# A change to a kernel

A Trainium2 kernel in raw Bass. Each change is traced through the code before it is run; then its result is given, and at the end why.

## The inputs

From the reference program:

~~~python
kernel_name = 'mk_adj_resnorm_d4_adj_r2_c228e2'
~~~

The reference program's inputs, by name, type and shape:

~~~text
x: float32 [4096, 64]
adj: int32 [4096, 4096]
L0_gnn_entity_embs: float32 [4096, 64]
L0_gnn_W: float32 [64, 64]
L0_gnn_a: float32 [128, 1]
L1_gnn_W: float32 [64, 64]
L1_gnn_a: float32 [128, 1]
L2_gnn_a: float32 [128, 1]
L3_gnn_a: float32 [128, 1]
~~~

## The kernel

This version passes the check below. Parts that the changes do not touch are left out, as marked.

~~~python
import math
from contextlib import ExitStack
import concourse.bass as bass
from concourse import mybir
ALU = mybir.AluOpType
ACT = mybir.ActivationFunctionType
AX = mybir.AxisListType
F32 = mybir.dt.float32
BF16 = mybir.dt.bfloat16
U8 = mybir.dt.uint8
I32 = mybir.dt.int32
U16 = mybir.dt.uint16
F8 = mybir.dt.float8e4
RMAX = bass.bass_isa.ReduceOp.max
P = 128
SLOPE = (0.2, 0.2, 0.01, 0.2)
# ... lines 17 to 20 left out
STEP_BY = 135
STEP = STEP_BY / 16
KS = 64
LEVEL = 6.75
RANGE = KS * STEP
MAX_SQUARES = 1e8
GUARD = 33.0
TOP = 10.0
# ... lines 29 to 37 stand in the diff
LAGS = (7,) * 10 + (6,) * 4 + (5,) * 14 + (6, 6, 7, 7)
# ... lines 39 to 42 left out
def build(nc, x, adj, ent, W0, a0, W1, a1, a2, a3, out):
    N, F = x.shape
    NB = N // P
    SB = 4
    NS = NB // SB
    CW = SB * P
    F1 = F + 1
    RING = 4
    URING = 8
    CHUNK = 2048
    NCH = N // CHUNK
    LAYERS = 4
    HALF = N // 2
# ... lines 56 to 59 left out
    NT = NB // SB
    ctx = ExitStack()
    with ctx:
        def sb(name, shape, dt):
            return ctx.enter_context(nc.sbuf_tensor(name, shape, dt))
        def ps(name):
            return ctx.enter_context(nc.psum_tensor(name, [P, 512], F32))
        def sem(name):
            return ctx.enter_context(nc.semaphore(name))
        h = [sb("h0", [P, NB, F1], F32), sb("h1", [P, NB, F1], F32)]
        agg = sb("agg", [P, NB, F1], F32)
        tmp = sb("tmp", [P, NB, F1], F32)
        identf = sb("identf", [P, P], F32)
        negb = sb("negb", [P, P], BF16)
        onesf = sb("onesf", [P, P], F32)
        picks = sb("picks", [65, P], BF16)
        wmat = sb("wmat", [F, 2, F], F32)
        acol = sb("acol", [F, LAYERS, 2], F32)
        arep = sb("arep", [F, 2 * LAYERS, P], F32)
        wt = sb("wt", [F, 2, F], F32)
        wrow = sb("wrow", [P, LAYERS, 2, F], F32)
        E = sb("E", [F1, 2, F1], F32)
        colsum = sb("colsum", [F1, P], F32)
        meanrow = sb("meanrow", [P, F1], F32)
        scol = sb("scol", [P, NB], F32)
        dcol = sb("dcol", [P, NB], F32)
        ycol = sb("ycol", [P, NB], F32)
        st = sb("st", [P, 8, NB], F32)
        ext = sb("ext", [P, 4], F32)
        exta = sb("exta", [P, 4], F32)
        drow = sb("drow", [P, N], F32)
        nat = sb("nat", [P, 2, SB, N], BF16)
        ring = sb("ring", [P, 4 * SB * CW], F32)
        rmax = sb("rmax", [P, SB, NCH], F32)
        sm = sb("sm", [P, 8, SB], F32)
        diag = sb("diag", [P, 4, SB, P], F32)
        stg = sb("stg", [P, 2, NB, CW], U8)
        numF = sb("numF", [P, 2 * CW], F32)
        bins = sb("bins", [P, CW], BF16)
        both = sb("both", [KS, CW], BF16)
        fold = sb("fold", [P, F], F32)
# ... lines 101 to 107 stand in the diff
        choice = sb("choice", [P, 1], I32)
        qcol = sb("qcol", [P, 2, NB], F32)
# ... lines 110 to 113 left out
        wcol = sb("wcol", [P, NB], F32)
        rcol = sb("rcol", [P, NB], F32)
        exps = ring[:, :].rearrange("p (r k i) -> p r k i", r=4, k=SB)
        U = ring[:, 0:4096].rearrange("p (r i) -> p r i", r=URING)
        junk = ring[:, 4096:5120].bitcast(BF16)
        xrow = ring[:, 5120:6144].rearrange("p (h i) -> p h i", h=2)
        s2hi = ring[0:65, 6144:6656].bitcast(BF16).rearrange("p (h i) -> p h i", h=2)
        s2r = ring[0:65, 6656:7168]
# ... lines 122 to 127 stand in the diff
        T = nat[:, 0].rearrange("p k j -> p (k j)").bitcast(F32).rearrange("p (t i) -> p t i", t=TR)
        VD = nat[:, 1, 2, 0:2048].bitcast(F32).rearrange("p (b f) -> p b f", f=32)
        IND = nat[:, 1, 2, 2048:4096].rearrange("p (b k) -> p b k", k=KS)
        N16 = [nat[:, 0, k].rearrange("p (q j) -> p q j", j=NB) for k in range(SB)]
# ... lines 132 to 138 stand in the diff
        mtile = [mring[u].rearrange("p (i k) -> p i k", k=SB) for u in range(MR)]
        Wp = [ps(f"Wp{i}") for i in range(RING)]
# ... lines 141 to 150 stand in the diff
        out_ready = sem("out_ready")
# ... lines 152 to 154 left out
        x_v = x.rearrange("(p b) f -> p b f", b=NB)
        ent_v = ent.rearrange("(p b) f -> p b f", b=NB)
# ... lines 157 to 159 left out
        path = {n: sem(n) for n in (
            "diag_d", "drow_mm", "drow_ok", "cs_mm", "cs_ok", "mr_mm", "mr_ok",
            "binned", "diag_ok", "rows_mm", "rows_ev", "rows_ok", "turned", "saved", "stored0", "stored1",
            "w_full", "u_full", "p_full", "acc_full", "numt_ok", "nat_mm", "agg_ok")}
        L = [path | {n: sem(f"{n}_{l}") for n in (
# ... lines 165 to 172 stand in the diff
            "choice", "recips", "summed", "scaled", "activated", "squared", "normed",
            "d_ready", "q_ready", "w_ready", "vw_ready", "s_ready", "r_ready", "diags", "row_mm", "row_ok",
# ... lines 175 to 185 left out
        def branch(eng, fast, general):
# ... lines 187 to 190 left out
            with eng.Else():
                if eng is not nc.sync:
                    eng.wait_ge(Z["go"], 1)
                    eng.drain()
# ... lines 195 to 207 stand in the diff
                    sp.sem_inc(S[f"stored{half}"], 16)
                with sp.Fori(0, N - 2 * CW + 1, 2 * CW) as i0:
                    for half in range(2):
                        sp.wait_ge(S["saved"], i0 + (half + 1) * CW)
                        sp.dma_start(mask_v[:, :, bass.ds(i0 + half * CW, CW)], stg[:, half]).then_inc(
# ... lines 213 to 220 left out
            def mask_load(n):
                g, t = n // NT, n % NT
                at = HALF * SB * (g % 2)
                sp.dma_start(mring[n % MR], mask_t[:, t, at:at + HALF * SB]).then_inc(C[f"mask{n % MR}"], 16)
            def fast():
                sp.wait_ge(Z["stored1"], 16 * NS // 2)
                sp.wait_ge(Z["y_full"], NB * NS)
                for n in range(2, STEPS * NT):
                    if n >= MR:
                        sp.wait_ge(C["tiles"], SB * (n - MR + 1))
                    mask_load(n)
            def others():
                for u in range(2):
                    sp.wait_ge(C[f"mask{u}"], 16)
# ... lines 235 to 241 stand in the diff
                    clear(l)
            for s in range(NS):
                sp.wait_ge(Z["evacuated"], 2 * SB * (s + 1))
                sp.dma_start(mask_t[:, :, CW * SB * s:CW * SB * (s + 1)],
                             M[s % 2].rearrange("p (t i) -> p t i", t=NT)).then_inc(Z[f"stored{s % 2}"], 16)
            sp.wait_ge(Z["stored0"], 16 * NS // 2)
            sp.wait_ge(Z["stored1"], 16 * (NS // 2 - 1))
# ... lines 249 to 253 left out
            for half in range(2):
                sp.wait_ge(C["half_out"], half + 1)
                b = slice(HB * half, HB * half + HB)
                sp.dma_start(out_v[:, b], h[dst(LAYERS - 1)][:, b, 0:F]).then_inc(out_ready, 16)
            sp.wait_ge(out_ready, 32)
        @block.gpsimd
# ... lines 260 to 274 stand in the diff
                    for k in range(SB):
# ... lines 276 to 279 left out
                with pool.Fori(1, NS // 2) as J:
                    pool.wait_ge(S["turned"], J * 2 * NB - NB)
# ... lines 282 to 288 left out
            def others():
                for l in range(LAYERS):
# ... lines 291 to 293 left out
                    if l + 1 < LAYERS:
                        pool.wait_ge(L[l]["go"], 1)
# ... lines 296 to 301 stand in the diff
                for k in range(SB):
                    pool.wait_ge(Z["turned"], 2 * (SB * s + k + 1))
                    adj_load(s + 1, k)
            pool.drain().then_inc(Z["left"], 1)
            branch(pool, lambda: None, others)
# ... lines 307 to 326 stand in the diff
                e = E[:, 1 if l == 1 else 0, :]
                for b in range(NB):
                    mm = nc.tensor.matmul(accp[0][0:F1, 0:P], V[:, b, :], onesf[:, :], start=(b == 0), stop=(b == NB - 1))
                mm.then_inc(S["cs_mm"], 1)
                pe.wait_ge(S["cs_ok"], 1)
                nc.tensor.matmul(accp[0][:, 0:F1], colsum[:, :], e, start=True, stop=True).then_inc(S["mr_mm"], 1)
            def row_product(m):
                pe.wait_ge(C["diags"], m + 1)
                if m >= 2:
                    pe.wait_ge(C["row_ok"], m - 1)
                nc.tensor.matmul(rowp[m % 2][:, :], onesf[:, :], diag[:, m % SB], start=True,
                                 stop=True).then_inc(C["row_mm"], 1)
            def tile(g, b):
# ... lines 340 to 344 left out
                for c in range(SB):
                    a = F * (c % 2)
                    mm = nc.tensor.matmul(Wp[2 * (g % 2) + c // 2][a:a + F, :], values[:, b, :],
                                          T[:, n % TR, CW * c:CW * c + CW], start=(b == 0), stop=(b == NB - 1))
                mm.then_inc(C["used"], 1)
            def natural(g):
                e = 1 if 1 + g // 2 == 1 else 0
                pe.wait_ge(C["num_ok"], 2 * g + 2)
                for c in range(SB):
# ... lines 354 to 357 left out
                    for k in range(SB):
                        at = CW * (c // 2) + P * k
                        mm = nc.tensor.matmul(accp[c % 2][:, F1 * k:F1 * k + F1],
                                              numF[a:a + F, at:at + P], EF[a:a + F, e, :], start=True, stop=True)
                    mm.then_inc(C["turned_mm"], 1)
            def fast():
# ... lines 364 to 370 stand in the diff
                            row_product(SB * (g + 1) + ROWS_AT.index(b))
# ... lines 372 to 380 left out
            def general(l):
                S = L[l]
                V = h[src(l)]
# ... lines 384 to 455 left out
                with pe.Fori(0, NS // 2 - 1) as J:
                    super_block(J * 2 + 1, 1)
# ... lines 458 to 469 stand in the diff
                    n = 2 * (SB * s + k) + m
                    if n >= 2:
                        pe.wait_ge(Z["evacuated"], n - 1)
                    for t in range(SB):
                        mm = nc.tensor.transpose(rowp[m][:, P * t:P * t + P], NW[k][:, SB * m + t, :], identf[:, :])
                    mm.then_inc(Z["turned"], 1)
            def count(s):
# ... lines 477 to 482 left out
                for b in range(NB):
                    a = KS * (b % 2)
                    mm = nc.tensor.matmul(accp[0][a:a + KS, :], IND[:, b, :], M8[s % 2][:, b // SB, :, b % SB],
                                          start=(b < 2), stop=(b >= NB - 2))
                mm.then_inc(Z["counted"], 1)
            def fold_bins(s):
# ... lines 489 to 491 left out
                nc.tensor.matmul(accp[1][0:KS, :], foldb[:, :], bins[:, :], start=True, stop=True).then_inc(
                    Z["folded"], 1)
            def levels(s):
                pe.wait_ge(Z["bins"], 2 * s + 2)
                nc.tensor.matmul(accp[0][:, :], onesb[:, :], both[:, :], start=True, stop=True).then_inc(
                    Z["levels"], 1)
            def sums0(s, t):
# ... lines 499 to 504 stand in the diff
                num, den = Wp[2 * (s % 2)], Wp[2 * (s % 2) + 1]
# ... lines 506 to 509 left out
                for k in range(SB):
                    mm = nc.tensor.matmul(den[32 * k:32 * k + 32, :], VD[:, SB * t + k, :], exps[:, n % 4, k, :],
                                          start=(t == 0), stop=(t == NT - 1))
                mm.then_inc(Z["t_used"], 1)
            def natural0(s):
                pe.wait_ge(Z["num_ok"], 2 * s + 2)
                bank = Wp[2 * (s % 2)]
                for k in range(SB):
                    nc.tensor.matmul(bank[:, F1 * k:F1 * k + F], numF[:, P * k:P * k + P], fold[:, :],
                                     start=True, stop=True)
                    mm = nc.tensor.matmul(bank[:, F1 * k + F:F1 * k + F1], numF[:, CW + P * k:CW + P * k + P],
# ... lines 521 to 556 stand in the diff
                nc.scalar.activation(colsum[:, :], accp[0][0:F1, 0:P], ACT.Copy).then_inc(S["cs_ok"], 1)
                act.wait_ge(S["mr_mm"], 1)
                nc.scalar.activation(meanrow[:, :], accp[0][:, 0:F1], ACT.Copy).then_inc(S["mr_ok"], 1)
# ... lines 560 to 636 left out
            def weights(f):
                column_weights(f)
                row_weights(f)
            def row(f, c):
                half, m = f % 2, SB * f + c
                act.wait_ge(C["row_mm"], m + 1)
                at = CW * (SB * half + c)
                nc.scalar.activation(drow[:, at:at + CW], rowp[m % 2][:, :], ACT.Copy).then_inc(C["row_ok"], 1)
            def prepare(f):
# ... lines 646 to 653 left out
                for c in range(SB):
                    for k in range(SB):
                        b = HB * half + SB * c + k
                        mm = nc.scalar.activation(diag[:, c, k, :], identf[:, :], ACT.Copy, scale=rcol[:, b:b + 1])
                    mm.then_inc(C["diags"], 1)
# ... lines 659 to 664 stand in the diff
                for l in range(LAYERS):
# ... lines 666 to 676 left out
            def general(l):
# ... lines 678 to 728 left out
                    super_block(J * 2 + 2, 0, J + 1)
# ... lines 730 to 746 stand in the diff
                    b = SB * t + k
# ... lines 748 to 753 stand in the diff
            def none_in_both(s):
                act.wait_ge(Z["folded"], s + 1)
                nc.scalar.activation(both[:, :], accp[1][0:KS, :], ACT.Exp, scale=100.0, bias=lev[0:KS, 0:1],
                                     accum_out=empty[:, s:s + 1]).then_inc(Z["bins"], 1)
            def sums_out(s):
                if s:
                    act.wait_ge(Z["nat_mm"], s)
                act.wait_ge(Z["t_used"], NT * (s + 1))
                for m in range(2):
                    nc.scalar.activation(numF[:, CW * m:CW * m + CW], Wp[2 * (s % 2) + m][:, :],
                                         ACT.Copy).then_inc(Z["num_ok"], 1)
            def natural_out(s):
                act.wait_ge(Z["nat_mm"], s + 1)
# ... lines 767 to 806 stand in the diff
        @block.vector
        def _(dve):
# ... lines 809 to 823 left out
            def rows_of(col, n):
                return col.unsqueeze(2).to_broadcast([P, n, F])
            def dots(l, t):
                node, col = ((h[res(l)], scol), (h[src(l)], dcol))[t]
                v.tensor_tensor(tmp[:, :, 0:F], node[:, :, 0:F],
                                wrow[:, l, t, :].unsqueeze(1).to_broadcast([P, NB, F]), ALU.mult)
                dve.drain()
                v.tensor_reduce(col[:, :], tmp[:, :, 0:F], AX.X, ALU.add)
                dve.drain()
            def column_scores(l):
# ... lines 834 to 836 left out
                dve.drain().then_inc(L[l]["ext_ready"], 1)
                v.tensor_scalar(ycol[:, :], dcol[:, :], -(1.0 - SLOPE[l]), None, ALU.mult)
            def row_scores_of(l):
# ... lines 840 to 908 stand in the diff
                v.tensor_reduce(bound[:, 1, :], tmp[:, 0:LAYERS - 1, 0:F], AX.X, ALU.add)
                dve.drain()
                v.tensor_scalar(bound[:, 2, :], bound[:, 1, :], 1e-30, None, ALU.add)
                dve.drain()
                rsqrt(bound[:, 3, :], bound[:, 2, :], bound[:, 4, :])
                v.scalar_tensor_tensor(out=bound[:, 0, :], in0=bound[:, 1, :], scalar=1.01 * F ** 0.5,
                                       in1=bound[:, 3, :], op0=ALU.mult, op1=ALU.mult)
                dve.drain()
                v.tensor_reduce(bound[:, 5, 0:1], bound[:, 0, :], AX.X, ALU.max)
                dve.drain()
# ... lines 919 to 1183 left out
            def leave(l):
                S = L[l]
                dve.wait_ge(S["agg_ok"], NS)
                dve.wait_ge(S["mr_ok"], 1)
# ... lines 1188 to 1193 stand in the diff
                    general(l)
# ... lines 1195 to 1198 left out
                        dve.drain()
# ... lines 1200 to 1214 stand in the diff
                    dve.wait_ge(Z["row_ok"], NT)
                cs = slice(CW * s, CW * s + CW)
# ... lines 1217 to 1219 left out
            def weights0(s, t):
                n = NT * s + t
                if t == 0:
                    dve.wait_ge(Z["evacuated"], 2 * SB * (s + 1))
                if n >= 4:
                    dve.wait_ge(Z["t_used"], n - 3)
                for k in range(SB):
                    b = SB * t + k
# ... lines 1228 to 1242 stand in the diff
                v.tensor_scalar(lev[:, 7:8], exta[:, 3:4], MAX_BOUND / MAX_SQUARES, None, ALU.mult)
                dve.wait_ge(Z["bins"], 2 * NS)
# ... lines 1245 to 1255 left out
            def next_rows():
# ... lines 1257 to 1259 left out
                for c in range(SB):
                    v.tensor_tensor(diag[:, c], identf[:, :].unsqueeze(1).to_broadcast([P, SB, P]),
                                    rcol[:, SB * c:SB * c + SB].unsqueeze(2).to_broadcast([P, SB, P]),
                                    ALU.mult).then_inc(C["diags"], 1)
                v.tensor_tensor(VW[1][:, B0, 0:F - 1], h[0][:, B0, 0:F - 1],
                                wcol[:, B0].unsqueeze(2).to_broadcast([P, HB, F - 1]), ALU.mult)
                v.tensor_copy(VW[1][:, B0, F - 1:F], wcol[:, B0].unsqueeze(2))
# ... lines 1267 to 1290 stand in the diff
                                    (invert, add_up, center, norm, columns, row_scores)[stage](0)
# ... lines 1292 to 1313 left out
~~~

## The check

Each version is built for the chip and then run in the instruction-level simulator with its race detector on. The run must end, and the outputs must be finite and agree with the reference within bounds. A version can fail by a data race, a semaphore race, a deadlock, NaN or inf, wrong values, a read of memory that it has not written, or a refusal by the build. The simulator fills memory that was never written with NaN and refuses most reads of bytes that still belong to an earlier tile.

## Change 1, to the kernel above

~~~diff
--- before.py
+++ after.py
@@ -29,9 +29,15 @@
 W_TOP = 60.0
 LOW = 120.0
 MASK = 64.0
-DVE_AT = ((1, 4, 8, 11, 13), (5, 10, 14, 16, 18), (5, 9, 13, 16, 18), (5, 8, 12, 15, 18))
-FIRST_AT = (((5, 4), 0), ((5, 7), 1), ((6, 4), 2), ((6, 5), 3), ((6, 7), 4), ((7, 0), 5), ((7, 2), 6), ((7, 7), 7))
-NEGATIVE_AT = (5, 6)
+DVE_AT = ((4, 6, 9, 12, 14), (5, 10, 14, 16, 18), (5, 9, 13, 16, 18), (5, 8, 12, 15, 18))
+FIRST_AT = (((4, 7), 0), ((5, 2), 1), ((5, 4), 2), ((5, 6), 3), ((6, 4), 4), ((6, 6), 5), ((7, 1), 7), ((7, 5), 6))
+NEGATIVE_AT = (5, 0)
+ROWS0_AT = (2, 3, 4, 5)
+TURN_FROM = (2, 0, -2)
+EMPTY_AFTER = (3, 2, 0)
+COUNT_AT = (5, 3, 1)
+NONE_AT = (7, 7, 5)
+BOTH_AT = (7, 7, 6)
 NATURAL_AT = 1
 ROWS_AT = (24, 25, 26, 27)
 TERMS_AT, PRODUCTS_AT, EVACUATE_AT, SPLIT_AT = 24, 28, 29, 29
@@ -101,7 +107,10 @@
         foldb = sb("foldb", [P, F], BF16)
         onesb = sb("onesb", [KS, P], BF16)
         pick4 = sb("pick4", [P, 1], F32)
-        steps_i = sb("steps_i", [P, KS], I32)
+        count_row = sb("count_row", [P, P], F32)
+        lane = sb("lane", [P, 32], F32)
+        base = sb("base", [P, 1], F32)
+        warep = sb("warep", [F, P], F32)
         steps = sb("steps", [P, KS], F32)
         empty = sb("empty", [KS, NS], F32)
         lev = sb("lev", [P, 8], F32)
@@ -122,6 +131,9 @@
         s2mid = ring[0:65, 7168:7424].bitcast(BF16)
         s2rows = ring[0:65, 7424:7936].bitcast(BF16).rearrange("p (h i) -> p h i", h=2)
         numT = numF[0:F1, 0:CW]
+        ent_t = ring[:, 4096:6144].rearrange("p (b f) -> p b f", f=F)
+        x_t = ring[:, 6144:8192].rearrange("p (b f) -> p b f", f=F)
+        xT = [diag[0:F, c].rearrange("p k j -> p (k j)") for c in range(SB)]
         VW = [nat[:, 1, k].bitcast(F32).rearrange("p (b f) -> p b f", f=F) for k in range(2)]
         MT = sb("MT", [F, 2 * F], F32)
         EF = sb("EF", [P, 2, F1], F32)
@@ -132,7 +144,7 @@
         N8 = [nat[:, 0, k].bitcast(U8).rearrange("p (q j) -> p q j", j=2 * NB)[:, :, 0:NB] for k in range(SB)]
         NW = [nat[:, 0, k].bitcast(F32).rearrange("p (q t) -> p t q", t=2 * NT) for k in range(SB)]
         M = [stg[:, m].rearrange("p b i -> p (b i)") for m in range(2)]
-        MW = [M[m].bitcast(I32).rearrange("p (t i) -> p t i", t=NT) for m in range(2)]
+        MW = [M[m].bitcast(U16).rearrange("p (t i) -> p t i", t=NT) for m in range(2)]
         MB = [M[m].rearrange("p (t i k) -> p t i k", t=NT, k=SB) for m in range(2)]
         M8 = [M[m].bitcast(F8).rearrange("p (t i k) -> p t i k", t=NT, k=SB) for m in range(2)]
         mring = [M[u // 2][:, HALF * SB * (u % 2):HALF * SB * (u % 2 + 1)] for u in range(MR)]
@@ -141,10 +153,10 @@
         rowp = [ps("rowp0"), ps("rowp1")]
         accp = [ps("accp0"), ps("accp1")]
         maskT = nc.dram_tensor("maskT", [P, NB * N], U8, kind="Internal").ap()
+        loaded0 = sem("loaded0")
         loaded = sem("loaded")
         entities_loaded = sem("entities_loaded")
         x_loaded = sem("x_loaded")
-        consts = sem("consts")
         setup_pe = sem("setup_pe")
         setup_dve = sem("setup_dve")
         hready = sem("hready")
@@ -165,8 +177,8 @@
             "ext_ready", "ext_all", "elu_in", "elu_out", "left", "go") + tuple(
                 f"landed{i}" for i in range(2 * SB))} for l in range(LAYERS)]
         Z = {n: sem("z_" + n) for n in (
-            "ext_ready", "ext_all", "squares", "squares_all", "iota", "zeroed", "w_ready", "sc_ready", "cols_ready",
-            "values_ready", "ind_ready", "diags", "row_mm", "row_ok", "binned", "turned", "evacuated", "counted",
+            "ext_ready", "ext_all", "squares", "squares_all", "zeroed", "w_ready", "lev_ready", "cols_ready",
+            "values_ready", "ind_ready", "x_kept", "warep_ok", "xt_mm", "xt_ok", "row_mm", "row_ok", "binned", "turned", "evacuated", "counted",
             "bins", "folded", "levels", "x_ok", "e_full", "t_used", "num_ok", "nat_mm", "agg_ok",
             "y_full", "stored0", "stored1", "adj0", "adj1", "adj2", "adj3", "left", "go", "x_again")}
         C = {n: sem(n) for n in (
@@ -195,13 +207,11 @@
                 general()
         @block.sync
         def _(sp):
-            sp.dma_start(wmat[:, 0, :], W0).then_inc(loaded, 16)
-            for l, a in enumerate((a0, a1, a2, a3)):
-                sp.dma_start(acol[:, l, :], a.rearrange("(t f) o -> f (t o)", t=2),
-                             allow_slow_non_contiguous=True).then_inc(loaded, 16)
-            sp.dma_start(wmat[:, 1, :], W1).then_inc(loaded, 16)
-            sp.dma_start(h[1][:, :, 0:F], ent_v).then_inc(entities_loaded, 16)
-            sp.dma_start(h[0][:, :, 0:F], x_v).then_inc(x_loaded, 16)
+            sp.dma_start(wmat[:, 0, :], W0).then_inc(loaded0, 16)
+            sp.dma_start(acol[:, 0, :], a0.rearrange("(t f) o -> f (t o)", t=2),
+                         allow_slow_non_contiguous=True).then_inc(loaded0, 16)
+            sp.dma_start(ent_t, ent_v).then_inc(entities_loaded, 16)
+            sp.dma_start(x_t, x_v).then_inc(x_loaded, 16)
             def general(l):
                 S = L[l]
                 for half in range(2):
@@ -235,7 +245,8 @@
                 sp.wait_ge(Z["stored1"], 16 * NS // 2)
                 sp.wait_ge(Z["left"], 4)
                 sp.dma_start(h[0][:, :, 0:F], x_v).then_inc(Z["x_again"], 16)
-                sp.wait_ge(Z["x_again"], 16)
+                sp.dma_start(h[1][:, :, 0:F], ent_v).then_inc(Z["x_again"], 16)
+                sp.wait_ge(Z["x_again"], 32)
                 sp.drain().then_inc(Z["go"], 1)
                 for l in range(LAYERS):
                     general(l)
@@ -260,15 +271,14 @@
         def _(pool):
             def adj_load(s, k):
                 pool.dma_start(nat[:, 0, k, :], adj_v[s * SB + k]).then_inc(Z[f"adj{k}"], 16)
-            for k in range(SB):
+            nc.gpsimd.memset(VD[:, :, :], 0.0).then_inc(Z["zeroed"], 1)
+            pool.wait_ge(loaded0, 32)
+            adj_load(0, 0)
+            pool.wait_ge(entities_loaded, 16)
+            adj_load(0, 1)
+            pool.wait_ge(x_loaded, 16)
+            for k in range(2, SB):
                 adj_load(0, k)
-            nc.gpsimd.memset(identf[:], 0.0).then_inc(consts, 1)
-            pool.wait_ge(consts, 1)
-            nc.gpsimd.affine_select(out=identf[:], in_=identf[:], compare_op=ALU.not_equal, fill=1.0, base=0,
-                                    pattern=[[-1, P]], channel_multiplier=1).then_inc(consts, 1)
-            nc.gpsimd.iota(steps_i[:, :], pattern=[[STEP_BY, KS]], base=0, channel_multiplier=0).then_inc(
-                Z["iota"], 1)
-            nc.gpsimd.memset(VD[:, :, :], 0.0).then_inc(Z["zeroed"], 1)
             def general(l):
                 S = L[l]
                 def load(s, half):
@@ -296,6 +306,7 @@
                         pool.drain()
             pool.wait_ge(Z["ext_ready"], 1)
             nc.gpsimd.partition_all_reduce(exta[:, 0:2], ext[:, 0:2], P, RMAX).then_inc(Z["ext_all"], 1)
+            nc.gpsimd.tensor_copy(h[0][:, :, 0:F], x_t).then_inc(Z["x_kept"], 1)
             pool.wait_ge(Z["squares"], 1)
             nc.gpsimd.partition_all_reduce(exta[:, 3:4], ext[:, 3:4], P, RMAX).then_inc(Z["squares_all"], 1)
             for s in range(NS - 1):
@@ -307,20 +318,13 @@
         @block.tensor
         def _(pe):
             pe.wait_ge(setup_dve, 1)
-            for m in range(2):
-                nc.tensor.matmul(rowp[0][0:F, F * m:F * m + F], wmat[:, m, :], identf[0:F, 0:F],
-                                 start=True, stop=True).then_inc(setup_pe, 1)
+            pe.wait_ge(loaded0, 32)
+            nc.tensor.matmul(Wp[3][0:F, 0:F], wmat[:, 0, :], identf[0:F, 0:F], start=True,
+                             stop=True).then_inc(setup_pe, 1)
             pe.wait_ge(setup_dve, 2)
-            for l in range(LAYERS):
-                for t in range(2):
-                    n = 2 * l + t
-                    rhs = wt[:, l, :] if l < 2 else identf[0:F, 0:F]
-                    mm = nc.tensor.matmul(rowp[1][:, F * n:F * n + F], arep[:, n, :], rhs, start=True, stop=True)
-            mm.then_inc(setup_pe, 1)
-            pe.wait_ge(setup_dve, 3)
-            for m in range(2):
-                nc.tensor.matmul(rowp[0][:, F * m:F * m + F], MT[:, :], wmat[:, 1, :] if m else identf[0:F, 0:F],
-                                 start=True, stop=True).then_inc(setup_pe, 1)
+            nc.tensor.matmul(Wp[2][:, 0:F], arep[:, 1, :], wt[:, 0, :], start=True, stop=True).then_inc(setup_pe, 1)
+            nc.tensor.matmul(Wp[3][0:F, P:2 * P], wt[:, 0, :], arep[:, 0, :], start=True, stop=True).then_inc(
+                setup_pe, 1)
             def colsums(l):
                 S = L[l]
                 V = h[src(l)]
@@ -364,7 +368,11 @@
                 pe.sem_inc(C["used"], TR)
                 for g in range(STEPS):
                     for b in range(NB):
+                        if b == 0 and g < 2:
+                            pe.wait_ge(Z["agg_ok"], NS - 1 + g)
                         tile(g, b)
+                        if g == 0 and b == 1:
+                            natural0(NS - 1)
                         if g and b == NATURAL_AT:
                             natural(g - 1)
                         if g + 2 < STEPS + 1 and b in ROWS_AT:
@@ -458,12 +466,38 @@
                     super_block(J * 2 + 2, 0)
                 super_block(NS - 1, 1, last=True)
                 natural(NS - 1, accp[0])
+            def turn_x(c):
+                if c == 0:
+                    pe.wait_ge(x_loaded, 16)
+                if c >= 2:
+                    pe.wait_ge(Z["xt_ok"], c - 1)
+                for k in range(SB):
+                    mm = nc.tensor.transpose(Wp[c % 2][0:F, P * k:P * k + P], x_t[:, SB * c + k, :], identf[:, :])
+                mm.then_inc(Z["xt_mm"], 1)
             def s_row(c):
-                pe.wait_ge(Z["diags"], c + 1)
+                if c == 0:
+                    pe.wait_ge(Z["warep_ok"], 1)
+                pe.wait_ge(Z["xt_ok"], c + 1)
                 if c >= 2:
                     pe.wait_ge(Z["row_ok"], c - 1)
-                nc.tensor.matmul(accp[c % 2][:, :], onesf[:, :], diag[:, c % SB], start=True, stop=True).then_inc(
+                nc.tensor.matmul(accp[c % 2][:, :], warep[:, :], xT[c % SB], start=True, stop=True).then_inc(
                     Z["row_mm"], 1)
+            def more_weights(part):
+                if part == 0:
+                    pe.wait_ge(loaded, 16 * 4)
+                    nc.tensor.matmul(Wp[3][0:F, 0:F], wmat[:, 1, :], identf[0:F, 0:F], start=True,
+                                     stop=True).then_inc(setup_pe, 1)
+                    return
+                pe.wait_ge(setup_dve, 3)
+                for l in range(1, LAYERS):
+                    for t in range(2):
+                        n = 2 * l + t
+                        nc.tensor.matmul(Wp[2][:, F * n:F * n + F], arep[:, n, :],
+                                         wt[:, 1, :] if l == 1 else identf[0:F, 0:F], start=True, stop=True)
+                for m in range(2):
+                    mm = nc.tensor.matmul(Wp[3][:, F * m:F * m + F], MT[:, :],
+                                          wmat[:, 1, :] if m else identf[0:F, 0:F], start=True, stop=True)
+                mm.then_inc(setup_pe, 1)
             def turn0(s, k):
                 pe.wait_ge(Z["binned"], SB * s + k + 1)
                 for m in range(2):
@@ -499,6 +533,8 @@
                 n = NT * s + t
                 if t == 0 and s == 0:
                     pe.wait_ge(Z["values_ready"], 1)
+                if t == 0 and s == 1:
+                    pe.wait_ge(setup_dve, 4)
                 if t == 0 and s >= 2:
                     pe.wait_ge(Z["agg_ok"], s - 1)
                 pe.wait_ge(Z["e_full"], SB * (n + 1))
@@ -521,36 +557,45 @@
                                           pick4[:, :], start=True, stop=True)
                 mm.then_inc(Z["nat_mm"], 1)
             def first():
+                for c in range(2):
+                    turn_x(c)
                 for k in range(SB):
+                    for c in (2 * k, 2 * k + 1):
+                        s_row(c)
+                        if c + 2 < NT:
+                            turn_x(c + 2)
                     turn0(0, k)
-                    for c in range(2):
-                        s_row(2 * k + c)
                 count(0)
                 fold_bins(0)
                 levels(0)
-                turns = {NT * s + k + (1, 0, -1, -2)[min(s, 3)]: (s + 1, k) for s in range(NS - 1) for k in range(SB)}
+                turns = {NT * s + k + TURN_FROM[min(s, 2)]: (s + 1, k) for s in range(NS - 1) for k in range(SB)}
                 for s in range(NS):
-                    more, late = s + 1 < NS, (3, 2, 0)[min(s, 2)]
+                    more, at = s + 1 < NS, COUNT_AT[min(s, 2)]
                     for t in range(NT):
                         if NT * s + t in turns:
                             turn0(*turns[NT * s + t])
                         sums0(s, t)
+                        if s == 0 and t in (1, 5):
+                            more_weights(t // 5)
                         if t == 2 and s:
                             natural0(s - 1)
-                        if more and t == 2 + late:
+                        if more and t == at:
                             count(s + 1)
-                        if more and t == 3 + late:
+                        if more and t == at + 1:
                             fold_bins(s + 1)
-                        if more and t == 4 + late:
+                        if more and t == at + 2:
                             levels(s + 1)
-                for m in range(SB):
-                    row_product(m)
-                natural0(NS - 1)
+                        if s == NS - 1 and t in ROWS0_AT:
+                            row_product(ROWS0_AT.index(t))
             first()
             pe.drain().then_inc(Z["left"], 1)
             branch(pe, fast, others)
         @block.scalar
         def _(act):
+            for l, a in ((1, a1), (2, a2), (3, a3)):
+                act.dma_start(acol[:, l, :], a.rearrange("(t f) o -> f (t o)", t=2),
+                              allow_slow_non_contiguous=True).then_inc(loaded, 16)
+            act.dma_start(wmat[:, 1, :], W1).then_inc(loaded, 16)
             def colsums(l):
                 S = L[l]
                 act.wait_ge(S["cs_mm"], 1)
@@ -659,6 +704,8 @@
                 for c in range(SB):
                     row(f, c)
             def fast():
+                sums_out(NS - 1)
+                natural_out(NS - 1)
                 for f in range(1, STEPS + 2):
                     close(f)
             def others():
@@ -730,17 +777,15 @@
                 super_block(NS - 1, 1, NS // 2 - 1, last=True)
                 sums(NS - 1, 1)
                 turned_sums(NS - 1, accp[0])
-            def s_diag(c):
+            def x_out(c):
+                act.wait_ge(Z["xt_mm"], c + 1)
                 if c >= SB:
                     act.wait_ge(Z["row_mm"], c - SB + 1)
-                for k in range(SB):
-                    b = SB * c + k
-                    mm = nc.scalar.activation(diag[:, c % SB, k, :], identf[:, :], ACT.Copy, scale=rcol[:, b:b + 1])
-                mm.then_inc(Z["diags"], 1)
+                nc.scalar.activation(xT[c % SB], Wp[c % 2][0:F, :], ACT.Copy).then_inc(Z["xt_ok"], 1)
             def s_row(c):
                 act.wait_ge(Z["row_mm"], c + 1)
-                nc.scalar.activation(drow[:, CW * c:CW * c + CW], accp[c % 2][:, :], ACT.Copy).then_inc(
-                    Z["row_ok"], 1)
+                nc.scalar.activation(drow[:, CW * c:CW * c + CW], accp[c % 2][:, :], ACT.Identity,
+                                     scale=1.0 - SLOPE[0], bias=lev[:, 1:2]).then_inc(Z["row_ok"], 1)
             def powers(s, t):
                 n = NT * s + t
                 for k in range(SB):
@@ -748,6 +793,15 @@
                     act.wait_ge(Z["y_full"], SB * n + k + 1)
                     e = nc.scalar.activation(exps[:, n % 4, k, :], exps[:, n % 4, k, :], ACT.Exp,
                                              scale=1.0 / MASK, bias=ycol[:, b:b + 1]).then_inc(Z["e_full"], 1)
+            def evacuate0(s, k):
+                if k == 0 and s >= 2:
+                    act.wait_ge(Z[f"stored{s % 2}"], 16 * (s // 2))
+                    act.wait_ge(Z["y_full"], NB * (s - 1))
+                for m in range(2):
+                    act.wait_ge(Z["turned"], 2 * (SB * s + k) + m + 1)
+                    nc.scalar.activation(MW[s % 2][:, SB * m:SB * m + SB, 2 * P * k:2 * P * k + 2 * P],
+                                         rowp[m][:, :].bitcast(U16).rearrange("p (t i) -> p t i", t=SB),
+                                         ACT.Copy).then_inc(Z["evacuated"], 1)
             def none_above(s):
                 act.wait_ge(Z["counted"], s + 1)
                 nc.scalar.activation(bins[:, :], accp[0][:, :], ACT.Exp, scale=-1.0).then_inc(Z["bins"], 1)
@@ -767,40 +821,46 @@
                 nc.scalar.activation(agg[:, SB * s:SB * s + SB, :], Wp[2 * (s % 2)][:, 0:SB * F1].rearrange(
                     "p (k f) -> p k f", k=SB), ACT.Copy).then_inc(Z["agg_ok"], 1)
             def first():
+                act.wait_ge(setup_pe, 3)
+                nc.scalar.activation(warep[:, :], Wp[3][0:F, P:2 * P], ACT.Copy).then_inc(Z["warep_ok"], 1)
                 act.wait_ge(entities_loaded, 16)
-                nc.scalar.activation(ring[:, 0:NB * F].rearrange("p (b f) -> p b f", f=F), h[1][:, :, 0:F],
+                nc.scalar.activation(ring[:, 0:NB * F].rearrange("p (b f) -> p b f", f=F), ent_t,
                                      ACT.Square, accum_out=ext[:, 3:4])
                 act.drain().then_inc(Z["squares"], 1)
-                act.wait_ge(Z["sc_ready"], 1)
+                for c in range(2):
+                    x_out(c)
+                act.wait_ge(Z["lev_ready"], 1)
                 nc.scalar.activation(wcol[:, :], dcol[:, :], ACT.Exp, scale=SLOPE[0],
                                      bias=lev[:, 3:4]).then_inc(Z["w_ready"], 1)
-                s_diag(0)
                 for c in range(NT):
-                    if c + 1 < NT:
-                        s_diag(c + 1)
                     s_row(c)
+                    if c + 2 < NT:
+                        x_out(c + 2)
+                    if c % 2:
+                        evacuate0(0, c // 2)
                 none_above(0)
                 none_in_both(0)
                 act.wait_ge(Z["cols_ready"], 1)
                 for s in range(NS):
-                    more = s + 1 < NS
+                    more, m = s + 1 < NS, min(s, 2)
                     for t in range(NT):
                         powers(s, t)
+                        if more and t - EMPTY_AFTER[m] in range(SB):
+                            evacuate0(s + 1, t - EMPTY_AFTER[m])
                         if t == 3 and s:
                             sums_out(s - 1)
                         if t == 5 and s:
                             natural_out(s - 1)
                         if s == NEGATIVE_AT[0] and t == NEGATIVE_AT[1]:
                             negative_exp(0)
-                        if more and t == (6 if s > 1 else 7):
+                        if more and t == NONE_AT[m]:
                             none_above(s + 1)
-                    if more:
-                        none_in_both(s + 1)
-                weights(0)
-                sums_out(NS - 1)
-                for c in range(SB):
-                    row(0, c)
-                natural_out(NS - 1)
+                        if more and t == BOTH_AT[m]:
+                            none_in_both(s + 1)
+                        if s == NS - 1 and t >= SB:
+                            row(0, t - SB)
+                    if s == NS - 2:
+                        weights(0)
             first()
             act.drain().then_inc(Z["left"], 1)
             branch(act, fast, others)
@@ -840,69 +900,75 @@
                 dots(l, 0)
                 dve.drain().then_inc(hready, 1)
             v.memset(onesf[:], 1.0)
+            for q in range(4):
+                v.memset(base[32 * q:32 * q + 32, :], 32.0 * q)
+            dve.drain()
+            v.tensor_tensor_scan(count_row[:, :], onesf[:, :], onesf[:, :], -1.0, ALU.mult, ALU.add)
+            dve.drain()
+            v.transpose(lane[:, :], count_row[:, 0:32])
+            dve.drain()
+            v.tensor_scalar(identf[:], count_row[:, :], base[:, 0:1], lane[:, 0:1], ALU.subtract, ALU.is_equal)
+            dve.drain().then_inc(setup_dve, 1)
             v.memset(eps[:], EPS)
             v.memset(onesb[:], LEVEL)
             v.memset(lev[:, 0:1], -200.0)
-            v.memset(picks[:], 0.0)
-            for b in range(2):
-                v.memset(h[b][:, :, F:F1], 1.0)
-            dve.drain()
-            for r in (0, 32, 64):
-                v.memset(picks[r:r + 1, :], 1.0)
-            dve.wait_ge(consts, 2)
-            v.tensor_scalar(negb[:], identf[:], -1.0, None, ALU.mult)
-            dve.wait_ge(loaded, 16 * 6)
-            for m in range(2):
-                v.tensor_copy(E[:, m, :], identf[0:F1, 0:F1])
-            dve.drain()
-            v.tensor_copy(E[0:F, 1, 0:F], wmat[:, 1, :])
+            v.tensor_scalar(steps[:, :], count_row[:, 0:KS], STEP, None, ALU.mult)
+            dve.wait_ge(loaded0, 32)
+            def replicate(n, to):
+                v.tensor_tensor(arep[:, n:to, :], onesf[0:F, :].unsqueeze(1).to_broadcast([F, to - n, P]),
+                                acol[:, :, :].rearrange("f l t -> f (l t)")[:, n:to].unsqueeze(2).to_broadcast(
+                                    [F, to - n, P]), ALU.mult)
+            replicate(0, 2)
+            dve.wait_ge(setup_pe, 1)
+            v.tensor_copy(wt[:, 0, :], Wp[3][0:F, 0:F])
             dve.drain().then_inc(setup_dve, 1)
+            v.tensor_tensor(fold[:, :], identf[:, 0:F], identf[:, F:P], ALU.add)
+            v.tensor_reduce(pick4[:, :], identf[:, :].rearrange("p (q r) -> p q r", r=32)[:, :, 0], AX.X, ALU.add)
             dve.wait_ge(setup_pe, 2)
-            v.tensor_copy(wt[:, :, :], rowp[0][0:F, 0:2 * F].rearrange("p (m f) -> p m f", m=2))
-            v.tensor_tensor(arep[:, :, :], onesf[0:F, :].unsqueeze(1).to_broadcast([F, 2 * LAYERS, P]),
-                            acol[:, :, :].rearrange("f l t -> f (l t)").unsqueeze(2).to_broadcast(
-                                [F, 2 * LAYERS, P]), ALU.mult)
-            dve.drain().then_inc(setup_dve, 1)
-            last = identf[0:F, F - 1:F]
-            for q in range(2):
-                v.tensor_scalar(MT[:, F * q:F * q + F - 1], identf[0:F, 0:F - 1], last, None, ALU.subtract)
-                v.memset(MT[:, F * q + F - 1:F * q + F], 0.0)
-            dve.drain().then_inc(setup_dve, 1)
-            dve.wait_ge(setup_pe, 3)
-            v.tensor_copy(wrow[:, :, :, :].rearrange("p l t f -> p (l t f)"), rowp[1][:, :])
+            v.tensor_copy(wrow[:, 0, 1, :], Wp[2][:, 0:F])
+            v.tensor_copy(foldb[:, :], fold[:, :])
             dve.drain()
             dve.wait_ge(entities_loaded, 16)
-            dots(0, 1)
+            v.tensor_tensor(tmp[:, :, 0:F], ent_t, wrow[:, 0, 1, :].unsqueeze(1).to_broadcast([P, NB, F]), ALU.mult)
+            dve.drain()
+            v.tensor_reduce(dcol[:, :], tmp[:, :, 0:F], AX.X, ALU.add)
+            dve.drain()
             v.tensor_reduce(ext[:, 0:1], dcol[:, :], AX.X, ALU.max)
             v.tensor_reduce(ext[:, 1:2], dcol[:, :], AX.X, ALU.min, negate=True)
             dve.drain().then_inc(Z["ext_ready"], 1)
-            dve.wait_ge(setup_pe, 5)
-            v.tensor_copy(EF[:, :, 0:F], rowp[0][:, 0:2 * F].rearrange("p (m f) -> p m f", m=2))
-            for m in range(2):
-                v.tensor_tensor(EF[:, m, F:F1], identf[:, F - 1:F], identf[:, P - 1:P], ALU.add)
-            v.tensor_tensor(fold[:, :], identf[:, 0:F], identf[:, F:P], ALU.add)
-            v.tensor_reduce(pick4[:, :], identf[:, :].rearrange("p (q r) -> p q r", r=32)[:, :, 0], AX.X, ALU.add)
-            dve.wait_ge(Z["iota"], 1)
-            v.tensor_scalar(steps[:, :], steps_i[:, :], 1.0 / 16, None, ALU.mult)
-            dve.drain()
-            v.tensor_copy(foldb[:, :], fold[:, :])
-            dve.wait_ge(x_loaded, 16)
-            dots(0, 0)
-            dve.wait_ge(Z["ext_all"], 1)
             BETA = 1.0 - SLOPE[0]
-            v.tensor_tensor(lev[:, 4:5], exta[:, 0:1], exta[:, 1:2], ALU.add)
-            v.tensor_scalar(lev[:, 1:2], exta[:, 0:1], BETA, TOP + LOW - GUARD, ALU.mult, ALU.add)
-            v.tensor_scalar(lev[:, 2:3], exta[:, 0:1], -BETA, -LOW, ALU.mult, ALU.add)
-            v.tensor_scalar(lev[:, 3:4], exta[:, 0:1], -SLOPE[0], W_TOP, ALU.mult, ALU.add)
-            dve.drain()
-            v.tensor_scalar(lev[:, 5:6], lev[:, 4:5], BETA, TOP + LOW - KS * LEVEL, ALU.mult, ALU.add)
-            v.tensor_scalar(rcol[:, :], scol[:, :], BETA, lev[:, 1:2], ALU.mult, ALU.add)
-            dve.drain().then_inc(Z["sc_ready"], 1)
-            v.tensor_scalar(ycol[:, :], dcol[:, :], BETA, lev[:, 2:3], ALU.mult, ALU.add)
-            dve.drain().then_inc(Z["cols_ready"], 1)
-            v.tensor_scalar(qcol[:, 1, :], ycol[:, :], -1.0, TOP - GUARD, ALU.mult, ALU.add)
-            v.tensor_scalar(qcol[:, 0, :], dcol[:, :], exta[:, 1:2], None, ALU.add)
-            dve.drain()
+            def constants():
+                dve.wait_ge(Z["ext_all"], 1)
+                v.tensor_tensor(lev[:, 4:5], exta[:, 0:1], exta[:, 1:2], ALU.add)
+                v.tensor_scalar(lev[:, 1:2], exta[:, 0:1], BETA, TOP + LOW - GUARD, ALU.mult, ALU.add)
+                v.tensor_scalar(lev[:, 2:3], exta[:, 0:1], -BETA, -LOW, ALU.mult, ALU.add)
+                v.tensor_scalar(lev[:, 3:4], exta[:, 0:1], -SLOPE[0], W_TOP, ALU.mult, ALU.add)
+                dve.drain().then_inc(Z["lev_ready"], 1)
+                v.tensor_scalar(lev[:, 5:6], lev[:, 4:5], BETA, TOP + LOW - KS * LEVEL, ALU.mult, ALU.add)
+                v.tensor_scalar(ycol[:, :], dcol[:, :], BETA, lev[:, 2:3], ALU.mult, ALU.add)
+                dve.drain().then_inc(Z["cols_ready"], 1)
+                v.tensor_scalar(qcol[:, 1, :], ycol[:, :], -1.0, TOP - GUARD, ALU.mult, ALU.add)
+                v.tensor_scalar(qcol[:, 0, :], dcol[:, :], exta[:, 1:2], None, ALU.add)
+                dve.drain()
+            def more_weights(part):
+                if part == 0:
+                    dve.wait_ge(loaded, 16 * 4)
+                    replicate(2, 2 * LAYERS)
+                    dve.wait_ge(setup_pe, 4)
+                    v.tensor_copy(wt[:, 1, :], Wp[3][0:F, 0:F])
+                    for q in range(2):
+                        v.tensor_scalar(MT[:, F * q:F * q + F - 1], identf[0:F, 0:F - 1], identf[0:F, F - 1:F], None,
+                                        ALU.subtract)
+                        v.memset(MT[:, F * q + F - 1:F * q + F], 0.0)
+                    dve.drain().then_inc(setup_dve, 1)
+                    return
+                dve.wait_ge(setup_pe, 5)
+                v.tensor_copy(wrow[:, 1:LAYERS, :, :].rearrange("p l t f -> p (l t f)"), Wp[2][:, 2 * F:2 * LAYERS * F])
+                v.tensor_copy(EF[:, :, 0:F], Wp[3][:, 0:2 * F].rearrange("p (m f) -> p m f", m=2))
+                for m in range(2):
+                    v.tensor_tensor(EF[:, m, F:F1], identf[:, F - 1:F], identf[:, P - 1:P], ALU.add)
+                dve.drain().then_inc(setup_dve, 1)
+                bound_rows()
             def bound_rows():
                 v.tensor_tensor(tmp[:, 0:LAYERS - 1, 0:F], wrow[:, 1:LAYERS, 1, :], wrow[:, 1:LAYERS, 1, :], ALU.mult)
                 dve.drain()
@@ -1188,6 +1254,17 @@
                 dve.drain().then_inc(S["left"], 1)
             def others():
                 v.memset(s2rows[:, :, :], 0.0)
+                v.memset(picks[:], 0.0)
+                for b in range(2):
+                    v.memset(h[b][:, :, F:F1], 1.0)
+                v.tensor_scalar(negb[:], identf[:], -1.0, None, ALU.mult)
+                for m in range(2):
+                    v.tensor_copy(E[:, m, :], identf[0:F1, 0:F1])
+                dve.drain()
+                for r in (0, 32, 64):
+                    v.memset(picks[r:r + 1, :], 1.0)
+                v.tensor_copy(E[0:F, 1, 0:F], wmat[:, 1, :])
+                dve.drain()
                 for l in range(LAYERS):
                     column_scores(l)
                     row_scores_of(l)
@@ -1200,15 +1277,6 @@
             def binarise0(s, k):
                 dve.wait_ge(Z[f"adj{k}"], 16 * (s + 1))
                 v.tensor_scalar(N8[k], N16[k], 0.0, MASK, ALU.is_gt, ALU.mult).then_inc(Z["binned"], 1)
-            def evacuate0(s, k):
-                if k == 0 and s >= 2:
-                    dve.wait_ge(Z[f"stored{s % 2}"], 16 * (s // 2))
-                    dve.wait_ge(Z["y_full"], NB * (s - 1))
-                for m in range(2):
-                    dve.wait_ge(Z["turned"], 2 * (SB * s + k) + m + 1)
-                    v.tensor_scalar(MW[s % 2][:, SB * m:SB * m + SB, P * k:P * k + P],
-                                    rowp[m][:, :].bitcast(I32).rearrange("p (t i) -> p t i", t=SB), 0, None,
-                                    ALU.logical_shift_right).then_inc(Z["evacuated"], 1)
             def guard_rows(s):
                 dve.wait_ge(Z["levels"], s + 1)
                 if s == 0:
@@ -1228,15 +1296,15 @@
                     v.scalar_tensor_tensor(out=exps[:, n % 4, k, :], in0=drow[:, CW * s:CW * s + CW],
                                            scalar=qcol[:, 1, b:b + 1], in1=MB[s % 2][:, t, :, k], op0=ALU.max,
                                            op1=ALU.mult).then_inc(Z["y_full"], 1)
-            def values0():
-                dve.wait_ge(Z["iota"], 1)
+            def thresholds():
                 v.tensor_tensor(IND[:, :, :], qcol[:, 0, :].unsqueeze(2).to_broadcast([P, NB, KS]),
                                 steps[:, :].unsqueeze(1).to_broadcast([P, NB, KS]), ALU.is_ge).then_inc(
                     Z["ind_ready"], 1)
+            def values0():
                 dve.wait_ge(Z["w_ready"], 1)
                 dve.wait_ge(Z["zeroed"], 1)
                 v.tensor_copy(VD[:, :, 0:1], wcol[:, :].unsqueeze(2))
-                v.tensor_tensor(VW[0][:, :, :], h[1][:, :, 0:F], rows_of(wcol[:, :], NB), ALU.mult)
+                v.tensor_tensor(VW[0][:, :, :], ent_t, rows_of(wcol[:, :], NB), ALU.mult)
                 dve.drain().then_inc(Z["values_ready"], 1)
             def choose():
                 dve.wait_ge(Z["squares_all"], 1)
@@ -1267,24 +1335,27 @@
                 dve.drain().then_inc(C["vw_ready"], 1)
             def first():
                 binarise0(0, 0)
-                for k in range(SB):
-                    if k + 1 < SB:
-                        binarise0(0, k + 1)
-                    evacuate0(0, k)
+                constants()
+                thresholds()
+                binarise0(0, 1)
                 values0()
+                binarise0(0, 2)
+                binarise0(0, 3)
                 guard_rows(0)
+                dve.wait_ge(Z["x_kept"], 1)
                 for s in range(NS):
                     for t in range(NT):
                         weights0(s, t)
-                        if s + 1 < NS and t < SB:
-                            binarise0(s + 1, t)
-                        late = 0 if s else 2
-                        if s + 1 < NS and t - 1 - late in range(SB):
-                            evacuate0(s + 1, t - 1 - late)
+                        if s == 0 and t in range(1, SB + 1):
+                            binarise0(1, t - 1)
+                        if s and s + 1 < NS and t < 2:
+                            binarise0(s + 1, t + 2)
+                        if s + 2 < NS and t >= NT - 2:
+                            binarise0(s + 2, t - NT + 2)
+                        if s == 0 and t in (5, 7):
+                            more_weights((t - 5) // 2)
                         if s + 1 < NS and t == NT - 1:
                             guard_rows(s + 1)
-                        if s == 0 and t == SB:
-                            bound_rows()
                         for at, stage in FIRST_AT:
                             if at == (s, t):
                                 if stage < 6:
~~~

### Trace

1. The diff in order.
 - Constants: DVE_AT, FIRST_AT and NEGATIVE_AT move; new schedule tuples.
 - Buffers: `steps_i` goes; `count_row`, `lane`, `base`, `warep` are new; `ent_t`, `x_t` alias ring 4096:8192; `xT` aliases `diag`; MW becomes U16.
 - Semaphores: `consts`, `iota`, `sc_ready`, `diags` go from their sets; `loaded0`, `lev_ready`, `x_kept`, `warep_ok`, `xt_mm`, `xt_ok` arrive.
 - SP: first loads to `loaded0`, `ent_t`, `x_t`; the fallback reloads h[0] and h[1].
 - Pool: identity and iota go; adjacency loads are gated; `x_t` is copied to h[0].
 - PE: setup moves to Wp[3], Wp[2]; `turn_x`, a new `s_row`, `more_weights`; natural0(NS-1) moves into fast.
 - ACT: four DMAs, `x_out`, `evacuate0`; sums_out and natural_out of the last block move to fast.
 - DVE: scan-built identity, `constants`, `more_weights`, `thresholds`, a new loop.

2. Sizes. CW=512, NB*CW in `stg` and the [P,NB] layouts, with `ent_t` of 2048 floats at F=64, give NB=32, N=4096, NS=8, NT=8. `exps` is 4 slots of 2048 floats over ring 0:8192, so slot 2 is 4096:6144 (`ent_t`) and slot 3 is 6144:8192 (`x_t`). Growth per partition is 128+32+1+128 floats less 64, near 0.9 KiB.

3. Does `weights0` overwrite `ent_t` or `x_t` before their readers? DVE writes slot 2 at n=2. Readers of `ent_t` are ACT Square, DVE dots and `values0`. The DVE readers precede in its queue with `dve.drain()`. Square is followed by `act.drain().then_inc(Z["squares"])`; DVE's first loop waits come through `guard_rows(0)` on `levels`, which follows folding, which follows `none_above(0)` on ACT after that drain. Ordered. Slot 3 readers: `turn_x` on PE, all before `levels(0)`, and the Pool copy, closed by `dve.wait_ge(Z["x_kept"], 1)`. Square writes ring 0:2048, slot 0, also before its drain. These close.

4. Who writes h[0] and h[1] afterwards? Pool copies x to h[0][:, :, 0:F]. h[1] is no longer loaded; `values0` reads `ent_t`, and the fallback reloads both with `wait_ge(Z["x_again"], 32)`. The ones column h[b][:, :, F:F1] is now set only in `others`; the fast path printed slices 0:F-1 and F-1:F of VW, not column F. Fallback `E`, `picks`, `negb` are written in `others` before `column_scores`, whose drain increments `ext_ready`.

5. Identity. Scan: state = 1*state + 1 from -1, giving 0..127. `transpose(lane, count_row[:, 0:32])` transposes 32x32 blocks, so lane[32q+r, c] = r. `identf = (count - base) == lane` gives j-32q == r, thus j == p. Correct, and `base` memsets start at partitions 0, 32, 64, 96. `steps = count*STEP` equals k*135/16. Correct. The drain precedes setup_dve=1, met by PE.

6. Setup counts. DVE setup_dve: 1 identity, 2 after wt[0] with arep 0:2, 3 `more_weights(0)`, 4 `more_weights(1)`. PE setup_pe: 1, 2, 3, then 4 in part 0, 5 in part 1. DVE waits 1, 2, 4, 5; ACT waits 3. PE's part 0 waits `loaded` 64: three acol and wmat[:, 1], four DMAs from ACT. Full sums agree.
 The first DVE `dve.wait_ge(setup_pe, 2)` reads Wp[2] while PE then writes Wp[3]: different banks. DVE's read of Wp[3] for wt[0] precedes setup_dve 2, after which PE writes Wp[3] again. ACT reads Wp[3] for `warep` after 3.

7. `warep` = W0 a_row replicated: lhsT wt[0] = W0 transposed [F', F], rhs arep 0 gives W0·a. Then `s_row` contracts F over `warep` [F,P] and `xT` [F,512]: s in every row. ACT adds scale 0.8 and bias lev[:,1:2], as rcol did. `xT` uses columns SB*c+k by P, the same order as the diag version.

8. Banks of `turn_x`: Wp[0], Wp[1]. turn_x(c+2) waits xt_ok ≥ c+1: c=2 waits 1, evacuated Wp[0]. ACT x_out(4) waits row_mm ≥ 1 before overwriting xT[0]. ACT x_out 0,1 are before lev_ready; then s_row(0), x_out(2), s_row(1), x_out(3), evacuate0(0,0). PE: turn 0,1; s_row0, turn2, s_row1, turn3, turn0(0,0). turn0(0,1) needs evacuated ≥1, 2, and s_row(2) needs xt_ok 3 and row_ok 1. PE s_row(4) in k=2 follows turn0(0,1), which needs binned 2 and evacuated from evacuate0(0,0), which ACT issues after x_out(3). No cycle.
 DVE: binarise0(0,1) follows `constants` and `thresholds`, and `values0` waits w_ready, from ACT after lev_ready; no dependence on PE's later work. Closes. `accp` after s_row: count(0) writes accp[0], last read by ACT s_row(6); ACT's evacuate0(0,3), after it in the queue, precedes what count must wait on (lines 477 to 482 are left out).

9. Wp[2] and Wp[3] with sums0. s=0 uses Wp[0], Wp[1]; `more_weights` uses Wp[2], Wp[3] at t=1 and t=5; sums0(1,0) waits setup_dve 4. DVE issues part 0 at t=5, after weights0(0,5), and part 1 at t=7. PE after sums0(0,5) waits setup_dve 3. DVE weights0(0,6), n=6, needs t_used 3; DVE part 0 needs setup_pe 4, issued at PE t=1. Fine. DVE part 1 at t=7 needs weights0(0,7): t_used 4, and setup_pe 5, issued after sums0(0,5). No cycle. ACT powers do not wait on it directly.

10. The U16 evacuation: does ACT Copy keep the bits? Transposed words hold four bytes of 0 or 64 taken from an fp32 view; each U16 is 0, 64, 16384 or 16448, exact through fp32. Source PSUM reads may be any dtype; SBUF output U16. Words: 2*P columns per k. MW[s][:, t, 256k:256k+256] matches 128 words. Correct.

11. Evacuation and binarise order. N8/N16 slots: adj_load(s+1,k) waits turned 2*(SB*s+k+1). DVE binarise0(2,0) at s=0, t=6,7 then s=1, t=0,1 for k=2,3; block 1 is done at s=0, t=1..4. Turns for s=0: n=0+k+2 → block 1 at t=2..5; s=1: n=8+k → block 2; s≥2: 8s+k-2. binarise0(3,0) at s=1, t=6 matches turn at n=14.
 ACT evacuate s=0: t=3..6; s=1: t=2..5; s≥2: t=0..3. count at 5, 3, 1: at s=0, PE's count(1) at t=5 follows turn0(1,3) issued before sums0(0,5). It needs evacuated(1,3), ACT t=6, after powers(0,6), needing y_full for n=6. DVE weights0(0,6) needs t_used 3. But DVE reaches n=6 only after `more_weights(0)`, satisfied by PE t=1. Fine. s=1: turn0(2,3) at t=3, evacuated at ACT t=5, needing t_used for n=13-4 =9, whereas PE has issued sums0 through n=11. Fine. s≥2: count at t=1, turn at k=3 is t=1; ACT evacuates at t=3 and DVE needs n=8s+3, t_used up to 8s. PE has issued 8s+1. Fine.

12. ACT waits in evacuate0(s+1) for `stored` and y_full ≥ NB*s (block s+1 → NB*s): at s=2,t=0, block 3 waits y_full 64, blocks 0 and 1. PE reading M8 of block 1 in count(1) precedes through levels(1), guard_rows(1). Closed. `none_above(s+1)` at t=7, 7, 5 and both 7, 7, 6: bins feeds PE fold at t=6, 4, 2. s=0: PE fold at t=6 waits ACT t=7's none_above, after powers(0,7), y_full n=7 needing t_used 4, but DVE reaches weights0(0,7) with t_used 4; then part 1 waits setup_pe 5 from PE t=5, issued after sums0(0,5), before count. Closes. s=1: fold at t=4 waits ACT t=7: weights0(1,7), n=15 needs t_used 12, i.e. sums0(1,3) done; PE issued through 1,3 before count (t=3), then sums0(1,4) before fold. Passes. s=2: fold at t=2 (after n=8s+2) needs ACT t=5: DVE n=8s+5 needs t_used 8s+2; has 8s+3. levels at t=3 after sums 8s+3 needs bins from ACT t=6, DVE n=8s+6, t_used 8s+3; fine.

13. natural0(s-1) at t=2: PE waits num_ok from sums_out at ACT t=3, after powers(s,3), DVE n=8s+3. PE has issued 8s+2. At s≥2 sums0(s,0) waits agg_ok s-1, from natural_out(s-2) at t=5 of the prior block. Fine.

14. End. row(0,·) at s=7, t≥4 writes drow[:, 0:2048] (half 0); block 7's weights0 reads drow 3584:4096, and blocks 0..3 are past. `weights(0)` after s=6 writes wcol, rcol; `next_rows` writes diag from rcol, whose stage must land before row_product at t=2..5. FIRST_AT stage 7 is at (7,1) and stage 6 at (7,5). Its dispatch and negative_exp lie in partly left-out lines. ACT waits in weights(0) need DVE stages up to 5, which sit at (6,6). ACT issues weights(0) after powers(6,7). If a stage 7 waits on it at (7,1), ACT needs only DVE's earlier work. row_product m=0 needs diags; rowp free after evacuate of block 7. wcol rewritten by ACT while VD/VW[0] were already copied. No cycle.
 rowp: row_product(0) has no wait on `evacuated` 64 for m<2, but count(7) waits on the evacuations earlier in PE order (lines left out), and levels likewise.

15. Fast: PE tile(0,0) waits agg_ok 7, then natural0(7) needs num_ok 16 from ACT sums_out, then tile(1,0) waits agg_ok 8. tile(0,·) uses Wp[0], Wp[1]; block 7 used Wp[2], Wp[3]. T is nat[:, 0], free by then. Fallback `others` skips block 7, harmless since it recomputes. numF writes by fast's sums_out wait nat_mm 7. Closes.

16. Weighing. The riskiest access is slot 3 over `x_t`, closed by `x_kept`. The other exposure is the interleaving of stages in block 7 with unprinted waits. The printed counts agree, so a pass is forecast.

Verdict before the run: it passes the check (chance of passing: 70 in 100).

### Result

The version failed with a data race.

~~~text
RaceCondition: Single-core race (core 0)
READ(fold) without proper synchronization with prior op WRITE(fold) which is DVE instruction #15, but this READ is only synchronized with DVE instructions through #14.
Prior Instruction I-14288 : DVE TensorTensor out=[dt.float32@fold_set:[[64, 128], [1, 64]]] in=[dt.float32@identf_set:[[128, 128], [1, 64]], dt.float32@identf_set+64:[[128, 128], [1, 64]]] op=AluOpType.add 
Current Instruction I-14292 : DVE TensorCopy out=[dt.bfloat16@foldb_set:[[64, 128], [1, 64]]] in=[dt.float32@fold_set:[[64, 128], [1, 64]]] 
~~~

## Trying a fix

The message has DVE instruction #15, the TensorTensor that adds the two halves of `identf` into `fold`, read back by the TensorCopy into `foldb` while only instructions through #14 are known complete. In the changed setup, `fold` is written after the drain that raises `setup_dve` to 2. The `pick4` reduction, `dve.wait_ge(setup_pe, 2)` and the `wrow` copy follow. That wait counts PE work which does not depend on `fold`, and queue order on DVE is no completion. Before the change a `dve.drain()` stood between the two lines; the change moved the `foldb` copy up before the next drain. A repair has to put a drain between them. The drain after the `wrow` copy already exists, so placing the `foldb` copy behind it suffices. Among the other printed setup read-backs, those of `base`, `count_row`, `lane`, `identf`, `wrow` and `qcol` each have a drain.

~~~diff
--- before.py
+++ after.py
@@ -927,6 +927,6 @@
             dve.wait_ge(setup_pe, 2)
             v.tensor_copy(wrow[:, 0, 1, :], Wp[2][:, 0:F])
+            dve.drain()
             v.tensor_copy(foldb[:, :], fold[:, :])
-            dve.drain()
             dve.wait_ge(entities_loaded, 16)
             v.tensor_tensor(tmp[:, :, 0:F], ent_t, wrow[:, 0, 1, :].unsqueeze(1).to_broadcast([P, NB, F]), ALU.mult)
~~~

The drain now completes `fold`, `pick4` and `wrow` before `foldb` reads `fold`. The copy itself is completed by the drains around `dcol`, well before PE uses `foldb` in `fold_bins(0)`. No semaphore count or buffer size changes. The remaining risk is a second fault that this early race hid, chiefly in left-out stages that might still read `scol`, `rcol` or `h[1]` from the old setup, or in the order of `FIRST_AT`. The printed waits otherwise agree. Chance of passing: 72 in 100.

The patched version failed with a data race.

~~~text
RaceCondition: Single-core race (core 0)
READ(qcol) without proper synchronization with prior op WRITE(qcol) which is Activation instruction #347, but this READ is only synchronized with Activation instructions through #342.
Prior Instruction I-10333 : ACT Activation wait:S[d_ready]>=1 out=[dt.float32@qcol_set+32:[[64, 128], [1, 16]]] in=[dt.float32@dless_set:[[32, 128], [1, 16]], 0, 0.8, 0] func=ActivationFunctionType.Exp  update:S[q_ready]++1
[cut]
~~~

### A second try, on top of the first

The first fault is gone; another that it hid now shows. ACT instruction #347 writes `qcol[:, 1, 0:16]` for the next layer; the reader is cut. The change calls `weights(0)` after block 6, so #347 is likely the first instruction of `column_weights(0)`: #342 plus the four of `powers(6, 7)` gives #346. DVE knows block 6 only through `guard_rows(7)` and `t_used`, so the reader is likely `weights0(7, 0)`, which takes `qcol[:, 1, b:b + 1]`. Before the change `weights(0)` followed every `y_full`. A wait alone would let block 7 read the next layer's values, and delaying `weights(0)` would likely deadlock `next_rows` at (7, 1). Layer 0 needs its own column. `count_row[:, 64:96]` is idle once `identf` and `steps` are made. `wcol`, `rcol` and `drow` show no such late reader in print.

~~~diff
--- before.py
+++ after.py
@@ -135,4 +135,5 @@
         x_t = ring[:, 6144:8192].rearrange("p (b f) -> p b f", f=F)
         xT = [diag[0:F, c].rearrange("p k j -> p (k j)") for c in range(SB)]
+        qlow = count_row[:, KS:KS + NB]
         VW = [nat[:, 1, k].bitcast(F32).rearrange("p (b f) -> p b f", f=F) for k in range(2)]
         MT = sb("MT", [F, 2 * F], F32)
@@ -948,5 +949,5 @@
                 v.tensor_scalar(ycol[:, :], dcol[:, :], BETA, lev[:, 2:3], ALU.mult, ALU.add)
                 dve.drain().then_inc(Z["cols_ready"], 1)
-                v.tensor_scalar(qcol[:, 1, :], ycol[:, :], -1.0, TOP - GUARD, ALU.mult, ALU.add)
+                v.tensor_scalar(qlow, ycol[:, :], -1.0, TOP - GUARD, ALU.mult, ALU.add)
                 v.tensor_scalar(qcol[:, 0, :], dcol[:, :], exta[:, 1:2], None, ALU.add)
                 dve.drain()
@@ -1295,5 +1296,5 @@
                     b = SB * t + k
                     v.scalar_tensor_tensor(out=exps[:, n % 4, k, :], in0=drow[:, CW * s:CW * s + CW],
-                                           scalar=qcol[:, 1, b:b + 1], in1=MB[s % 2][:, t, :, k], op0=ALU.max,
+                                           scalar=qlow[:, b:b + 1], in1=MB[s % 2][:, t, :, k], op0=ALU.max,
                                            op1=ALU.mult).then_inc(Z["y_full"], 1)
             def thresholds():
~~~

Block 7 now reads `qlow`, which only DVE writes, drained in `constants`, so the early `weights(0)` can fill `qcol[:, 1, 0:16]` for the next layer without touching it. No semaphore, wait or byte of space is added. The risk is a left-out line that still wants layer 0's values in `qcol[:, 1]`, or a further fault among the reordered stages of block 7 and the tail moved into `fast`. Chance of passing: 66 in 100.

The patched version passed the check.

The pass bears out both repairs together; neither was passed alone, and the patched version was not run on a chip. The patch cures the faults and keeps the early `weights(0)`, giving up no overlap in print. The reader in the second message is cut; that it lies in `weights0` is borne out by the pass, since the second patch moves only that function's reads, and the write that serves them, to `qlow`. "A repair has to put a drain between them" is too strict: a wait on an increment of the `fold` write itself would also order the read. "only through `guard_rows(7)` and `t_used`" is too narrow: `weights0(7, 0)` also waits on `evacuated`. That `column_weights(0)` writes `qcol`, and that delaying `weights(0)` would deadlock `next_rows`, were guesses at left-out lines.

## Why change 1 failed

The rule for `fold` is the first message's: program order on the Vector engine does not order a read after a write. PE's second increment of `setup_pe` depends only on Vector work up to `setup_dve` 2, so waiting for it adds nothing. Before the change, the `dve.drain()` after the `steps` line protected the copy.

The rule for `qcol` concerns a write from another engine: it needs an order against every remaining read, and the same bytes of a buffer can hold only one layer's values at a time. Before the change, `weights(0)` came after `powers(7, 7)`, whose `y_full` waits covered every read in `weights0`.

On a chip, harm from the `fold` pair is unlikely (not run). The Trainium skill's VectorE page says back-to-back dependent operations can read stale data, but that one intervening Vector operation removed it in its measurements. Here `pick4` and the `wrow` copy intervene. That is no guarantee; the same page says AWS's compiler treats such a read as needing a semaphore.

The trace in hindsight. No step visited the `fold` pair. Step 6 came nearest: it quoted `dve.wait_ge(setup_pe, 2)` and checked counts and PSUM banks ("Full sums agree"). It never asked which Vector instructions that wait covers, nor looked at the SBUF operands beside it. Step 1 summarised the reordered Vector setup without its drains. The printed diff showed the loss: the removed side has `dve.drain()` immediately before `v.tensor_copy(foldb[:, :], fold[:, :])`, and the added side has not.

Step 14 came nearest to the second fault. It placed `weights(0)` after block 6 and named `wcol`, `rcol` and `drow`, but did not consider `qcol`, which the printed `weights0` still reads in block 7. The body of `column_weights` is left out, so that write could not be read there. The move itself was printed, and it was a reason to ask what else the call fills.

Step 16 named the stages in block 7 as an exposure, but weighed unprinted waits rather than the lifetime of a buffer. The patched version settles both places.

To carry over. When a setup block on one engine is reordered, list for each read of a buffer written earlier on that engine the drain, or the wait on an increment that follows the write's completion, that now lies between them. A wait on another engine's semaphore counts only if that engine's increment itself depends on the write. When a call that prepares the next layer is moved earlier, list every buffer it fills and the last read of the present layer's values in each.
